# A change to a kernel

A Trainium2 kernel in raw Bass. Each change is traced through the code before it is run; then its result is given, and at the end why.

## The inputs

From the reference program:

~~~python
kernel_name = 'mk_decoder_postln_d1_seqx_r8_e9cbe8'
~~~

The reference program's inputs, by name, type and shape:

~~~text
x: float32 [8, 128, 128]
ctx_1024: float32 [8, 128, 128]
L0_attn_qkv_w: float32 [384, 128]
L0_attn_qkv_b: float32 [384]
L0_attn_proj_w: float32 [128, 128]
L0_attn_proj_b: float32 [128]
L0_attn_rel_emb: float32 [16, 199, 8]
L0_xattn_wq: float32 [128, 128]
L0_xattn_wk: float32 [128, 128]
L0_xattn_wv: float32 [128, 128]
L0_xattn_wo: float32 [128, 128]
L0_ffn_router_w: float32 [64, 128]
L0_ffn_correction_bias: float32 [64]
L0_ffn_up_w: float32 [64, 128, 64]
L0_ffn_down_w: float32 [64, 64, 128]
L0_ffn_shared_up_w: float32 [128, 256]
L0_ffn_shared_down_w: float32 [256, 128]
~~~

## The kernel

This version passes the check below. Parts that the changes do not touch are left out, as marked.

~~~python
from contextlib import ExitStack
import concourse.bass as bass
from concourse import mybir
F32 = mybir.dt.float32
BF16 = mybir.dt.bfloat16
F16 = mybir.dt.float16
F32R = mybir.dt.float32r
ALU = mybir.AluOpType
ACT = mybir.ActivationFunctionType
AX = mybir.AxisListType
NB, L, D = 8, 128, 128
H, HD = 16, 8
NG, GH = 4, 4
# ... lines 14 to 18 left out
SCALE = float(HD) ** -0.5
EPS = 1e-5
TINY = 1e-18
E, TOPK, EG, TOPG = 64, 8, 8, 4
ES = E // EG
IM = 64
NPAIR = E // 2
NSH = 2
ROUTE_SCALE = 2.5
HB = 4
HT = HB * L
NV = HD + 1
NU = NB * NG
# ... lines 32 to 38 stand in the diff
ROOT_SETS = NPAIR // ROOTS
LD = 4
# ... lines 41 to 56 stand in the diff
REST2 = 2 * NB
BS, BX, BP, BO, BM, BN = (1, 4, 0), 2, 3, 5, 6, 7
BH = (0, 1, 3, 4)
PREP_BANKS = [0, 1, 2, 3, 4, 6, 7]
TASKS = (["w_self", "x0", "x1", "q0", "q1", "rel", "k0", "k1", "v0", "v1", "w_cross", "ctx0", "ctx1",
          "vc0", "vc1", "w_router"]
         + [f"bias{n}" for n in range(L // 4)]
         + ["kc0", "kc1"])
def by_vector(task):
    if task.startswith("bias"):
# ... lines 67 to 71 left out
def piece(n):
    size = 2 * E * IM // NB
    return n // (NB // 2), slice(n % (NB // 2) * size, (n % (NB // 2) + 1) * size)
# ... lines 75 to 84 left out
def decoder_layer(nc, x, ctx_in, qkv_w, qkv_b, proj_w, proj_b, rel_emb, wq, wk, wv, wo,
                  router_w, corr, up_w, down_w, sh_up, sh_down, out):
    with ExitStack() as ctx:
        def sb(name, shape, dt=F32):
            return ctx.enter_context(nc.sbuf_tensor(name, shape, dt))
        def sem(name):
            return ctx.enter_context(nc.semaphore(name))
        ps = [ctx.enter_context(nc.psum_tensor(f"bank{n}", [128, 512], F32)) for n in range(8)]
        with ExitStack() as first:
            def sb1(name, shape, dt=F32):
                return first.enter_context(nc.sbuf_tensor(name, shape, dt))
# ... lines 96 to 102 left out
        w_hi = sb("w_hi", [128, 2, E * IM], F32R)
        w_lo = sb("w_lo", [128, 2, E * IM], F32R)
        x2_hi = sb("x2_hi", [128, NB * L], F32R)
        x2_lo = sb("x2_lo", [128, NB * L], F32R)
        sh_hi = sb("sh_hi", [128, 2, NSH * 128], F32R)
        sh_lo = sb("sh_lo", [128, 2, NSH * 128], F32R)
        with ExitStack() as second:
            def sb2(name, shape, dt=F32):
                return second.enter_context(nc.sbuf_tensor(name, shape, dt))
            incoming = sb2("incoming", [128, 2, 2 * E * IM // NB])
            probs = sb2("probs", [128, 3, 512])
            probs_t = sb2("probs_t", [128, 3, 512])
            k_bd2 = sb2("k_bd2", [128, NG, GH, L], F32R)
            q_stk2 = sb2("q_stk2", [128, NG, L], F32R)
            x1_t = sb2("x1_t", [128, 2, L])
            behind = sb2("behind", [128, 256])
            k_bd0 = sb2("k_bd0", [128, NG, GH, L], F32R)
            k_bd1 = sb2("k_bd1", [128, NG, GH, L], F32R)
            q_stk0 = sb2("q_stk0", [128, NG, L], F32R)
            q_stk1 = sb2("q_stk1", [128, NG, L], F32R)
# ... lines 123 to 127 left out
        ident = sb("ident", [128, 128])
# ... lines 129 to 138 left out
        qkvb_perm = sb("qkvb_perm", [2, D])
# ... lines 140 to 144 left out
        shared = sb("shared", [128, 2, NSH * 128])
# ... lines 146 to 151 left out
        k_bd = (k_bd0, k_bd1, k_bd2)
# ... lines 153 to 158 left out
        q_dram, qc_dram = (nc.dram_tensor(f"{n}_dram", (2, D, NB * L), F32, kind="Internal").ap() for n in ("q", "qc"))
        k_dram, kc_dram = (nc.dram_tensor(f"{n}_dram", (REPS, D, NB * L), F32, kind="Internal").ap() for n in ("k", "kc"))
        neg_max = sb("neg_max", [128, 4, GH])
# ... lines 162 to 167 left out
        moments = sb("moments", [128, 2, 2])
        ln_var = sb("ln_var", [128, 2, 1])
        rstd = sb("rstd", [128, 2, 1])
        eps_col = sb("eps_col", [128, 1])
# ... lines 172 to 192 left out
        comb_ln, root0, root_inv, root_sum = r_one, biased, erep, masked
# ... lines 194 to 207 left out
        ident_made = sem("ident_made")
        masks_made = sem("masks_made")
        consts_made = sem("consts_made")
        pads_made = sem("pads_made")
        xb_made = sem("xb_made")
# ... lines 213 to 219 stand in the diff
        q_split = sem("q_split")
        qc_split = sem("qc_split")
        k_kept = sem("k_kept")
        q_kept = sem("q_kept")
# ... lines 224 to 249 left out
        bias_ordered = sem("bias_ordered")
        bias_col = sem("bias_col")
# ... lines 252 to 256 left out
        mom_ready = sem("mom_ready")
        x_norm = sem("x_norm")
        exp_read = sem("exp_read")
        comb_ready = sem("comb_ready")
# ... lines 261 to 267 stand in the diff
        out_a = sem("out_a")
        a_chain = sem("a_chain")
        exp_done = sem("exp_done")
        pt_out_a = sem("pt_out_a")
        ot_out = sem("ot_out")
        ont_out = sem("ont_out")
        rstd_ready = sem("rstd_ready")
        xt_out = sem("xt_out")
# ... lines 276 to 278 left out
        scaled_ready = sem("scaled_ready")
        y_out_t = sem("y_out_t")
        yrstd_ready = sem("yrstd_ready")
        stored = sem("stored")
# ... lines 283 to 292 stand in the diff
            sp.dma_start(w_raw[:, 3, :], proj_w).then_inc(ld["w2"], 16)
            for f in range(2):
                sp.dma_start(x_tok[:, f * HB:(f + 1) * HB, :],
                             x[f * HB:(f + 1) * HB].rearrange("b i d -> i b d")).then_inc(ld[f"x{f}"], 16)
# ... lines 297 to 308 left out
            sp.dma_start(shared[:, 0, :], sh_up).then_inc(ld["sup"], 16)
            sp.dma_start(shared[:, 1, :].rearrange("p (c d) -> p c d", c=NSH),
                         sh_down.rearrange("(c i) d -> i c d", c=NSH)).then_inc(ld["sdn"], 16)
            def keep(store, parts, what, cols, kept):
                for part in parts:
                    sp.dma_start(store[part, :, cols], what[:, cols]).then_inc(kept, 16)
            def gather(B):
                b, r = B % NB, B % RING
                cols = slice(b * L, (b + 1) * L)
                if B >= RING:
                    sp.wait_ge(scores_ready, NG * (B - RING + 1))
                queries, keys = (q_dram, k_dram) if B < NB else (qc_dram, kc_dram)
                for rep in range(2):
                    sp.dma_start(q_stk[r][rep * 64:(rep + 1) * 64, :, :].bitcast(F32),
                                 queries[:, :, cols].rearrange("s (d h g) t -> (s d h) g t", h=GH, g=NG))\
                        .then_inc(stack_here[r], 16)
                for h4 in range(GH):
                    sp.dma_start(k_bd[r][h4::GH, :, h4, :].bitcast(F32),
                                 keys[:, :, cols].rearrange("s (d h g) t -> h (s d) g t", h=GH, g=NG)[h4])\
# ... lines 328 to 334 stand in the diff
                                 up_w[cols.start // IM:cols.stop // IM].rearrange("e d i -> d e i"))\
                        .then_inc(ld[f"piece{n % 2}"], 16)
                else:
                    sp.dma_start(incoming[:, n % 2, :].rearrange("p (c d) -> p c d", d=D),
                                 down_w.rearrange("(c e) i d -> (e i) c d", e=2)[:, cols.start // D:cols.stop // D])\
                        .then_inc(ld[f"piece{n % 2}"], 16)
# ... lines 341 to 351 left out
            sp.wait_ge(zeroed, 2)
            gather(0)
            gather(1)
            sp.wait_ge(zeroed, 3)
# ... lines 356 to 358 left out
            for B in range(RING, 2 * NB):
# ... lines 360 to 369 left out
                if 0 <= B - 7 < NB:
                    b = B - 7
                    cols = slice(b * L, (b + 1) * L)
                    sp.wait_ge(qc_split, 2 * (b + 1))
                    keep(qc_dram, (0,), q_hi, cols, qc_kept[b % 2])
                    keep(qc_dram, (1,), q_lo, cols, qc_kept[b % 2])
                if 2 <= B - 7 < NB:
                    load_piece(B - 7)
            for f in range(2):
# ... lines 379 to 385 stand in the diff
                for m in range(ROOT_SETS):
                    n = f * ROOT_SETS + m
                    if n >= ROOT_RING:
                        sp.wait_ge(scaled_ready, units_before(n - ROOT_RING + 1))
                    some = root_dram[2 * ROOTS * m:2 * ROOTS * (m + 1), cols].rearrange("(c e) t -> e c t", e=2)
# ... lines 391 to 399 left out
        def _(pool):
            chain = [0]
            def link(ins):
                chain[0] += 1
                ins.then_inc(pool_chain, 1)
                pool.wait_ge(pool_chain, chain[0])
            link(nc.gpsimd.memset(ident[:, :], 0.0))
            nc.gpsimd.affine_select(out=ident[:, :], in_=ident[:, :], compare_op=ALU.not_equal, fill=1.0,
                                    base=0, pattern=[[-1, 128]], channel_multiplier=1).then_inc(ident_made, 1)
            pool.wait_ge(ident_made, 1)
            nc.gpsimd.tensor_copy(identb[:, :], ident[:, :]).then_inc(pads_made, 1)
            nc.gpsimd.memset(tiny_col[:, :], TINY).then_inc(pads_made, 1)
            nc.gpsimd.memset(rel_t[:, :], 0.0).then_inc(pads_made, 1)
            nc.gpsimd.memset(v_aug[:, :, :, :, HD:NV], 1.0).then_inc(pads_made, 1)
            link(nc.gpsimd.memset(rel_mask[:, :], 0.0))
            link(nc.gpsimd.affine_select(out=rel_mask[:, :], in_=rel_mask[:, :], compare_op=ALU.is_ge, fill=-NEG,
# ... lines 416 to 423 stand in the diff
            nc.gpsimd.memset(eps_col[:, :], EPS).then_inc(consts_made, 1)
            nc.gpsimd.memset(gscore[:, :, 8:16], -3.0e38).then_inc(consts_made, 1)
            nc.gpsimd.memset(glist[:, :, TOPG:8], -3.0e38).then_inc(consts_made, 1)
            pool.wait_ge(spread_ready, 2)
            pool.wait_ge(q_high, 1)
            nc.gpsimd.tensor_tensor(q_lo[:, :].bitcast(F32R), q_t[:, :], q_hi[:, :], ALU.subtract).then_inc(q_split, 1)
            pool.wait_ge(k_high, 1)
            nc.gpsimd.tensor_tensor(k_t[:, :].bitcast(F32R), k_t[:, :], k_hi[:, :], ALU.subtract).then_inc(k_split, 1)
# ... lines 432 to 435 left out
            nc.gpsimd.tensor_tensor(x_tok[:, :, :], x_tok[:, :, :],
                                    pb_row[:, :].unsqueeze(1).broadcast_to([128, NB, D]), ALU.add).then_inc(xb_made, 1)
            pool.wait_ge(task_done, TASKS.index(f"bias{L // 4 - 1}") + 1)
            nc.gpsimd.memset(k_bd2[:, :, :, :].bitcast(F32), 0.0).then_inc(zeroed, 1)
# ... lines 440 to 443 left out
            nc.gpsimd.tensor_tensor(kc_t[:, :].bitcast(F32R), kc_t[:, :], k_hi[:, :], ALU.subtract).then_inc(k_split, 1)
            for B in range(2 * NB):
                if 0 <= B - 5 < NB:
                    b = B - 5
                    cols = slice(b * L, (b + 1) * L)
# ... lines 449 to 451 left out
                    nc.gpsimd.tensor_copy(q_hi[:, cols].bitcast(F32R), q_t[:, cols]).then_inc(qc_split, 1)
                    pool.wait_ge(qc_split, 2 * b + 1)
                    nc.gpsimd.tensor_tensor(q_lo[:, cols].bitcast(F32R), q_t[:, cols], q_hi[:, cols], ALU.subtract)\
                        .then_inc(qc_split, 1)
                if B >= NB:
                    b = B - NB
                    if b == 0:
                        pool.wait_ge(ld["sup"], 16)
                        pool.wait_ge(ld["sdn"], 16)
# ... lines 461 to 473 stand in the diff
                        cols = slice(b * L, (b + 1) * L)
                        pool.wait_ge(xt_out, NB + b + 1)
                        nc.gpsimd.tensor_tensor(x2_lo[:, cols], x2_t[:, cols], x2_hi[:, cols],
                                                ALU.subtract).then_inc(x2_split, 1)
                if k >= 0:
# ... lines 479 to 481 left out
                    nc.gpsimd.tensor_tensor(unit_lo[:, k % R], unit[:, k % 3], unit_hi[:, k % R],
                                            ALU.subtract).then_inc(lo_ready, 1)
        @block.tensor
        def _(pe):
# ... lines 486 to 491 left out
            def transposes(task, blocks, rows=128):
                start(task)
                for n, src in enumerate(blocks):
                    cols = src.shape[0]
                    last = nc.tensor.transpose(bank_of(task)[:, n * 128:n * 128 + cols], src, ident[0:cols, 0:cols])
# ... lines 497 to 506 left out
                                            start=True, stop=True)
                last.then_inc(task_done, 1)
            pe.wait_ge(ident_made, 1)
# ... lines 510 to 521 stand in the diff
            pe.wait_ge(out_a, out_count("x1", False))
            project("q1", w_t[:, 0, :], x_t, 1)
            pe.wait_ge(rel_ordered, 1)
            transposes("rel", [rel_perm[:, 0, :], rel_perm[:, 1, :]])
# ... lines 526 to 541 left out
            for n in range(L // 4):
                start(f"bias{n}")
                if n % 8 == 0:
                    pe.wait_ge(spread_ready, n // 8 + 1)
                for m in range(4):
                    i = 4 * n + m
                    last = nc.tensor.matmul(bank_of(f"bias{n}")[:, m * 128:(m + 1) * 128],
# ... lines 549 to 563 left out
            def scores(U):
                B, g = U // NG, U % NG
                b, r, bank = B % NB, B % RING, ps[BS[U % 3]]
# ... lines 567 to 570 left out
                if g == 0:
                    pe.wait_ge(stack_here[r], 16 * (2 + GH) * (B // RING + 1))
                if U < NU:
                    for h4 in range(GH):
                        row = head_of(g, h4) * NB + b
                        nc.tensor.matmul(bank[:, h4 * L:(h4 + 1) * L], pos[:, row, :], ident[:, :],
                                         start=(h4 == 0), stop=False, is_transpose=True, skip_group_check=True)
                else:
                    nc.tensor.matmul(bank[:, :].rearrange("p (h j) -> p h j", h=GH), identb[:, :],
                                     causal[:, :].unsqueeze(1).broadcast_to([128, GH, L]), start=True, stop=False,
# ... lines 581 to 586 left out
            def transpose_probs(U):
# ... lines 588 to 590 left out
                for h4 in range(GH):
                    last = nc.tensor.transpose(ps[BP][:, h4 * L:(h4 + 1) * L],
                                               probs[:, U % 3, h4 * L:(h4 + 1) * L], ident[:, :])
                last.then_inc(probst_ready, 1)
            def values_of(U):
                B, g = U // NG, U % NG
# ... lines 597 to 599 left out
                for h4 in range(GH):
                    last = nc.tensor.matmul(ps[BO][32 * h4:32 * h4 + NV, g * L:(g + 1) * L],
# ... lines 602 to 604 left out
            def back(B):
                pe.wait_ge(ot_out, B + 1)
                if B >= 1:
                    pe.wait_ge(on_ready, B)
                for g in range(NG):
                    last = nc.tensor.transpose(ps[BM][:, g * 128:(g + 1) * 128], o_t[:, B % 2, g * 128:(g + 1) * 128],
                                               ident[:, :])
# ... lines 612 to 620 stand in the diff
                pe.wait_ge(qc_out, B + 1) if B < NB else pe.wait_ge(logit_exp, B - NB + 1)
            def output_projection(B):
# ... lines 623 to 646 stand in the diff
                else:
                    nc.tensor.matmul(ps[BX][:, 0:E], x2_t[:, b * L:(b + 1) * L], rw_t[:, :],
# ... lines 649 to 656 stand in the diff
            def expert_up(k):
                f, c = k // CH, k % CH - NSH
                if k >= len(BH):
                    pe.wait_ge(scaled_ready, k - len(BH) + 1)
# ... lines 661 to 667 stand in the diff
                    w = [t[:, 0, c * 128:(c + 1) * 128] for t in (w_hi, w_lo)]
                else:
                    w = [t[:, 0, (c + NSH) * 128:(c + NSH + 1) * 128] for t in (sh_hi, sh_lo)]
                product(ps[BH[k % len(BH)]][:, :], w, [t[:, f * HT:(f + 1) * HT] for t in (x2_hi, x2_lo)],
                        True, True).then_inc(h_ready, 1)
            def expert_down(k):
# ... lines 674 to 679 left out
                if c >= 0:
                    w = [t[:, 1, c * 128:(c + 1) * 128] for t in (w_hi, w_lo)]
                else:
                    w = [t[:, 1, (c + NSH) * 128:(c + NSH + 1) * 128] for t in (sh_hi, sh_lo)]
                product(ps[(BO, BN)[f]][:, :], w, (unit_hi[:, k % R], unit_lo[:, k % R]), c == -NSH,
                        c == NPAIR - 1).then_inc(down_done, 1)
            def turn_y(f):
# ... lines 687 to 691 left out
                for n in range(HB):
                    last = nc.tensor.transpose(ps[BM][:, n * D:(n + 1) * D], y_t[:, n * L:(n + 1) * L], ident[:, :])
                last.then_inc(yback_ready, 1)
            for s in range(STEPS):
                k = s - MOE0
                if s < STAGES:
                    scores(s)
                if 0 <= k < 2 * CH:
# ... lines 700 to 711 stand in the diff
                if k == CH + LD + 2:
                    turn_y(0)
                if LD <= k:
                    expert_down(k - LD)
            turn_y(1)
        @block.scalar
        def _(act):
            chain = [0]
            def link(ins):
                chain[0] += 1
                ins.then_inc(a_chain, 1)
                act.wait_ge(a_chain, chain[0])
            act.preload_act_table_set("natural_log_exp_and_others")
# ... lines 725 to 730 stand in the diff
            link(nc.scalar.copy(qkvb_col[:, :], ps[5][:, 0:2]))
            nc.scalar.activation(q_t[:, 0:HT], done("q0"), ACT.Identity, bias=qkvb_col[:, 0:1]).then_inc(out_a, 1)
            nc.scalar.activation(q_t[:, HT:], done("q1"), ACT.Identity, bias=qkvb_col[:, 0:1]).then_inc(out_a, 1)
            link(nc.scalar.mul(kb_col[:, :], qkvb_col[:, 1:2], SCALE))
            for f in range(2):
                nc.scalar.activation(k_t[:, f * HT:(f + 1) * HT], done(f"k{f}"), ACT.Identity, bias=kb_col[:, :],
                                     scale=SCALE).then_inc(out_a, 1)
# ... lines 738 to 751 left out
            for n in range(L // 4):
                if not by_vector(f"bias{n}"):
                    nc.scalar.copy(pos[:, :, 4 * n:4 * n + 4],
                                   done(f"bias{n}").rearrange("p (i r) -> p r i", i=4)).then_inc(out_a, 1)
            act.wait_ge(k_kept, 16 * REPS)
            nc.scalar.mul(kc_t[:, 0:HT], done("kc0"), SCALE).then_inc(out_a, 1)
            nc.scalar.mul(kc_t[:, HT:], done("kc1"), SCALE).then_inc(out_a, 1)
            act.wait_ge(consts_made, 4)
            def exps(U):
# ... lines 761 to 763 left out
                for h4 in range(GH):
                    last = nc.scalar.activation(probs[:, U % 3, h4 * L:(h4 + 1) * L],
                                                ps[BS[U % 3]][:, h4 * L:(h4 + 1) * L], ACT.Exp,
                                                bias=neg_max[:, U % 4, h4:h4 + 1])
                last.then_inc(exp_done, 1)
            def probs_out(U):
# ... lines 770 to 772 left out
                nc.scalar.copy(probs_t[:, U % 3, :], ps[BP][:, :]).then_inc(pt_out_a, 1)
            def outputs_out(B):
                act.wait_ge(pv_done, NG * (B + 1))
                if B >= 2:
                    act.wait_ge(back_ready, B - 1)
                nc.scalar.copy(o_t[:, B % 2, :], ps[BO][:, :]).then_inc(ot_out, 1)
            def turned_out(B):
                act.wait_ge(ont_ready, B + 1)
# ... lines 781 to 789 stand in the diff
                b = B % NB
                if 2 <= B < NB:
                    act.wait_ge(q_ready, B - 1)
                if B == NB:
                    act.wait_ge(task_done, len(TASKS))
                dst = x1_t[:, b % 2, :] if B < NB else x2_t[:, b * L:(b + 1) * L]
                if B >= NB:
                    nc.scalar.copy(x2_hi[:, b * L:(b + 1) * L], ps[BN][:, 0:D])
                nc.scalar.copy(dst, ps[BN][:, 0:D]).then_inc(xt_out, 1)
            def queries_out(B):
                b = B % NB
                if B < NB:
                    act.wait_ge(q_ready, b + 1)
                    if b == 0:
                        act.wait_ge(q_split, 1)
                    nc.scalar.copy(q_t[:, b * L:(b + 1) * L], ps[BX][:, 0:L]).then_inc(qc_out, 1)
                else:
                    act.wait_ge(logit_ready, b + 1)
                    if b in (HB, HB + 2):
                        act.wait_ge(exp_read, (b - HB) // 2 + 1)
                    nc.scalar.activation(r_exp[:, b % HB, :], ps[BX][:, 0:E], ACT.Exp, scale=-1.0)\
                        .then_inc(logit_exp, 1)
            def weights_out(f):
# ... lines 813 to 815 left out
                        act.wait_ge(qc_kept[n], 16 * 2 * (NB // 2))
                nc.scalar.copy(root_t[:, f * HT:(f + 1) * HT], ps[BN][0:E, :]).then_inc(ct_out, 1)
            def first_roots(q):
                seqs = BATCHES[q][0]
# ... lines 820 to 826 stand in the diff
                    act.wait_ge(lo_ready, k - 2)
                if k >= R:
                    act.wait_ge(down_done, k - R + 1)
                nc.scalar.activation(unit[:, k % 3], scaled[:, k % 3], ACT.Square)
                nc.scalar.activation(unit_hi[:, k % R], scaled[:, k % 3], ACT.Square).then_inc(hi_ready, 1)
            def y_copy(f):
# ... lines 833 to 835 left out
                nc.scalar.copy(y_t[:, :], ps[(BO, BN)[f]][:, :]).then_inc(y_out_t, 1)
            def y_deviation(f):
                act.wait_ge(ymom_ready, f + 1)
                link(nc.scalar.activation(y_ln[:, :], y_mom[:, :, 1], ACT.Ln, bias=eps_col[:, :]))
# ... lines 840 to 861 stand in the diff
                    y_deviation(0)
            y_copy(1)
            y_deviation(1)
        @block.vector
        def _(dve):
            chain = [0]
            def link(ins):
                chain[0] += 1
                ins.then_inc(v_chain, 1)
                dve.wait_ge(v_chain, chain[0])
            def mark(ins):
                chain[0] += 1
                ins.then_inc(v_chain, 1)
            def settle():
                if chain[0]:
                    dve.wait_ge(v_chain, chain[0])
# ... lines 878 to 880 left out
            nc.vector.memset(ps[BO][:, :], 0.0).then_inc(bank_zero, 1)
            dve.wait_ge(ident_made, 1)
            nc.vector.tensor_reduce(head_mask[:, :], ident[:, :].rearrange("p (d h) -> p h d", h=H), AX.X, ALU.add).then_inc(heads_made, 1)
            dve.wait_ge(ld["qkvb"], 16)
            nc.vector.tensor_copy(qkvb_perm[:, :].rearrange("p (d h) -> p h d", h=H),
                                  qkvb_raw[:, :].rearrange("p (h d) -> p h d", h=H))\
                .then_inc(bias_ordered, 1)
# ... lines 888 to 902 left out
            def spread_queries(c):
                if c >= 2:
                    dve.wait_ge(task_done, TASKS.index(f"bias{8 * (c - 1) - 1}") + 1)
# ... lines 906 to 910 left out
            def values_out(half):
                nc.vector.tensor_tensor(v_aug[:, 0, half * HB:(half + 1) * HB, :, 0:HD],
                                        done(f"v{half}").rearrange("p (b h d) -> p b h d", b=HB, h=H),
                                        vb_row[:, :].rearrange("p (h d) -> p h d", h=H).unsqueeze(1)
                                        .broadcast_to([128, HB, H, HD]), ALU.add).then_inc(out_v, 1)
            def bias_out(n):
                nc.vector.tensor_tensor(pos[:, :, 4 * n:4 * n + 4], done(f"bias{n}").rearrange("p (i r) -> p r i", i=4),
                                        rel_mask[:, 4 * n:4 * n + 4].unsqueeze(1).broadcast_to([128, H * NB, 4]),
# ... lines 919 to 929 left out
            for n in range(L // 4):
# ... lines 931 to 934 left out
                if by_vector(f"bias{n}"):
                    bias_out(n)
            def maxima(U):
# ... lines 938 to 940 left out
                nc.vector.tensor_reduce(neg_max[:, U % 4, :], ps[BS[U % 3]][:, :].rearrange("p (h j) -> p h j", h=GH),
                                        AX.X, ALU.max, negate=True).then_inc(max_ready, 1)
            def probs_out(U):
# ... lines 944 to 946 left out
                nc.vector.tensor_copy(probs_t[:, U % 3, :], ps[BP][:, :]).then_inc(pt_out_v, 1)
            def normalise(B):
                dve.wait_ge(back_ready, B + 1)
                if B >= 2:
                    dve.wait_ge(ont_ready, B - 1)
                o = ps[BM][:, :].rearrange("p (h c) -> p h c", h=H)
                link(nc.vector.reciprocal(rden[:, B % 2, :], o[:, :, HD]))
                nc.vector.tensor_tensor(o_norm[:, B % 2, :].rearrange("p (h g d) -> p g h d", h=GH, g=NG),
                                        o[:, :, 0:HD].rearrange("p (g h) d -> p g h d", g=NG),
                                        rden[:, B % 2, :].rearrange("p (g h) -> p g h", g=NG).unsqueeze(3)
                                        .broadcast_to([128, NG, GH, HD]), ALU.mult).then_inc(on_ready, 1)
            def residual(B):
                dve.wait_ge(proj_ready, B + 1)
                if B == 0:
                    dve.wait_ge(xb_made, 1)
                base = (x_tok if B < NB else x1_tok)[:, B % NB, :]
                link(nc.vector.tensor_tensor(res[:, B % 2, :], ps[BX][:, 0:D], base, ALU.add))
                link(nc.vector.bn_stats(stats[:, B % 2, :], res[:, B % 2, :]))
                nc.vector.bn_aggr(moments[:, B % 2, :], stats[:, B % 2, :]).then_inc(mom_ready, 1)
            def layer_norm(B):
                dve.wait_ge(rstd_ready, B + 1)
                dst = (x1_tok if B < NB else x2_tok)[:, B % NB, :]
                nc.vector.tensor_scalar(dst, res[:, B % 2, :], moments[:, B % 2, 0:1], rstd[:, B % 2, :],
                                        ALU.subtract, ALU.mult).then_inc(x_norm, 1)
            def route(q, part):
                seqs = BATCHES[q][0]
                size, first = len(seqs), seqs[0] % HB
                all_n = slice(first, first + size)
                settle()
                if part == 0:
                    dve.wait_ge(logit_exp, seqs[-1] + 1)
                    dve.wait_ge(ld["corr"], 16)
                    nc.vector.tensor_scalar(r_one[:, all_n, :], r_exp[:, all_n, :], 1.0, None, ALU.add)\
                        .then_inc(exp_read, 1)
                    dve.wait_ge(exp_read, q + 1)
                    mark(nc.vector.reciprocal(score[:, all_n, :], r_one[:, all_n, :]))
                if part == 1:
                    mark(nc.vector.tensor_tensor(biased[:, all_n, :], score[:, all_n, :],
                                                 corr_row[:, :].unsqueeze(1).broadcast_to([128, size, E]), ALU.add))
                if 2 <= part < 6:
                    members = range(first + (part - 2) * size // 4, first + (part - 1) * size // 4)
# ... lines 988 to 992 left out
                if part == 6:
                    link(nc.vector.tensor_tensor(gscore[:, all_n, 0:EG],
                                                 top_in[:, all_n, :, 0], top_in[:, all_n, :, 1], ALU.add))
                    for n in range(first, first + size):
                        last = nc.vector.max(gtop[:, n, :], gscore[:, n, 0:EG])
                    link(last)
                    mark(nc.vector.tensor_copy(glist[:, all_n, 0:TOPG], gtop[:, all_n, 0:TOPG]))
                if part == 7:
# ... lines 1001 to 1003 left out
                if part == 8:
                    link(nc.vector.tensor_tensor(gkeep[:, all_n, :], grep[:, all_n, 0:EG],
                                                 gscore[:, all_n, 0:EG], ALU.not_equal))
                    mark(nc.vector.tensor_tensor(
                        masked[:, all_n, :].rearrange("p n (g e) -> p (n g) e", g=EG),
                        biased[:, all_n, :].rearrange("p n (g e) -> p (n g) e", g=EG),
                        gkeep[:, all_n, :].rearrange("p n g -> p (n g)").unsqueeze(2)
                        .broadcast_to([128, size * EG, ES]),
                        ALU.mult))
                if part == 9:
# ... lines 1014 to 1016 left out
                if part == 10:
                    for n in range(first, first + size):
                        last = nc.vector.match_replace(erep[:, n, :], etop[:, n, :], masked[:, n, :], 3.0e38)
                    link(last)
                    mark(nc.vector.tensor_tensor(chosen[:, all_n, :], erep[:, all_n, :], masked[:, all_n, :],
                                                 ALU.not_equal))
                if part == 11:
                    link(nc.vector.tensor_tensor(weight[:, all_n, :], score[:, all_n, :], chosen[:, all_n, :],
                                                 ALU.mult))
                    link(nc.vector.tensor_reduce(wsum[:, all_n], weight[:, all_n, :], AX.X, ALU.add))
                    link(nc.vector.tensor_scalar(wsum1[:, all_n], wsum[:, all_n], 1e-20, None, ALU.add))
                    mark(nc.vector.reciprocal(wrec[:, all_n], wsum1[:, all_n]))
                if part == 12:
                    if q >= 2:
                        dve.wait_ge(root_newton, q)
                    for n in range(first, first + size):
                        last = nc.vector.tensor_scalar(comb[:, n, :], weight[:, n, :], wrec[:, n:n + 1], ROUTE_SCALE,
                                                       ALU.mult, ALU.mult)
# ... lines 1035 to 1041 stand in the diff
                                                 ALU.add))
                    if q >= 2:
# ... lines 1044 to 1057 stand in the diff
                if k >= 3:
                    dve.wait_ge(hi_ready, k - 2)
                h = ps[BH[k % len(BH)]][:, :]
                if c >= 0:
                    n = f * ROOT_SETS + c // ROOTS
                    dve.wait_ge(roots_here[n % ROOT_RING], 32 * (n // ROOT_RING + 1))
                    ins = nc.vector.scalar_tensor_tensor(scaled[:, k % 3], h, 0.0, roots[:, n % ROOT_RING, c % ROOTS],
# ... lines 1065 to 1068 left out
            def y_residual(f, part):
                if part == 1:
                    for n in range(HB):
                        last = nc.vector.bn_stats(y_stats[:, n, :], y_res[:, n, :])
                    link(last)
# ... lines 1074 to 1080 left out
                link(nc.vector.tensor_tensor(y_res[:, :, :].rearrange("p n d -> p (n d)"), ps[BM][:, :],
                                             x2_tok[:, f * HB:(f + 1) * HB, :].rearrange("p n d -> p (n d)"), ALU.add))
            def y_norm(f):
                dve.wait_ge(yrstd_ready, f + 1)
                for n in range(HB):
                    last = nc.vector.tensor_scalar(y_out[:, f * HB + n, :], y_res[:, n, :], y_mom[:, n, 0:1],
                                                   y_rstd[:, n:n + 1], ALU.subtract, ALU.mult)
# ... lines 1088 to 1108 stand in the diff
                    y_residual(0, 1)
                if k == CH + LD + 6:
                    y_norm(0)
            y_residual(1, 0)
# ... lines 1113 to 1132 left out
~~~

## The check

Each version is built for the chip and then run in the instruction-level simulator with its race detector on. The run must end, and the outputs must be finite and agree with the reference within bounds. A version can fail by a data race, a semaphore race, a deadlock, NaN or inf, wrong values, a read of memory that it has not written, or a refusal by the build. The simulator fills memory that was never written with NaN and refuses most reads of bytes that still belong to an earlier tile.

## Change 1, to the kernel above

~~~diff
--- before.py
+++ after.py
@@ -32,7 +32,6 @@
 STAGES = 2 * NU
 LT = 2
 LV = LT + 1
-M = LV + NG + 1
 MOE0 = STAGES + LV
 CH = NPAIR + NSH
 ROOTS, ROOT_RING = 2, 5
@@ -41,16 +40,19 @@
 STEPS = MOE0 + 2 * CH + LD
 R = LD + 1
 PARTS = 14
-BACK, TURN, PROJ, TOKENS, USE = 0, 2, 4, 8, 10
-NORM = 7
-BATCHES = [(range(0, 2), 2), (range(2, 4), 3.5), (range(4, 6), 1.2), (range(6, 8), 1.2)]
-ROUTE0 = [NG * (NB + seqs[-1]) + M + USE + 2 for seqs, _ in BATCHES]
-ROUTE0[3] += NG
+GATHERED, BACK, TURN, PROJ, LOG, TOKENS, USE = 7, 8, 9, 10, 11, 12, 13
+BATCHES = [(range(0, 2), 1.25), (range(2, 4), 2.5), (range(4, 6), 1.2), (range(6, 8), 1.2)]
+ROUTE0 = [NG * (NB + seqs[-1]) + USE + 1 for seqs, _ in BATCHES]
+ROUTE0[3] += 3
 def part_step(q, part):
     return ROUTE0[q] + int(min(part, PARTS - 2) / BATCHES[q][1]) + (part == PARTS - 1)
 ROOTS_AT = [part_step(q, PARTS - 1) for q in range(len(BATCHES))]
 CT = [ROOTS_AT[1], ROOTS_AT[3] + 1]
-BY_POOL = 2
+def at_step(s, offset):
+    B, rest = divmod(s - offset, NG)
+    return B if rest == 0 and 0 <= B < 2 * NB else None
+def issued(s, offset):
+    return max(0, min((s - offset) // NG + 1, 2 * NB))
 REPS = 4
 ROWS = REPS * HD
 RING = 3
@@ -213,7 +215,7 @@
         pool_chain = sem("pool_chain")
         shared_high = sem("shared_high")
         w_high = sem("w_high")
-        w_split_p = sem("w_split_p")
+        w_split = sem("w_split")
         lo_ready = sem("lo_ready")
         zeroed = sem("zeroed")
         k_split = sem("k_split")
@@ -261,7 +263,6 @@
         root_ready = sem("root_ready")
         root_newton = sem("root_newton")
         hi_ready = sem("hi_ready")
-        w_split_v = sem("w_split_v")
         x2_split = sem("x2_split")
         ymom_ready = sem("ymom_ready")
         y_done = sem("y_done")
@@ -283,10 +284,6 @@
         block = ctx.enter_context(nc.Block())
         def bank_of(task):
             return ps[PREP_BANKS[TASKS.index(task) % len(PREP_BANKS)]]
-        def wait_split(eng, n):
-            eng.wait_ge(w_split_v, min(n + 1, BY_POOL))
-            if n >= BY_POOL:
-                eng.wait_ge(w_split_p, n + 1 - BY_POOL)
         @block.sync
         def _(sp):
             sp.dma_start(w_raw[:, 0:3, :], qkv_w.rearrange("(c r) d -> r c d", r=128)).then_inc(ld["w"], 16)
@@ -328,7 +325,7 @@
                         .then_inc(stack_here[r], 16)
             def load_piece(n):
                 if n >= 2:
-                    wait_split(sp, n - 2)
+                    sp.wait_ge(w_split, n - 1)
                 way, cols = piece(n)
                 if way == 0:
                     sp.dma_start(incoming[:, n % 2, :].rearrange("p (e i) -> p e i", i=IM),
@@ -379,7 +376,7 @@
                 cols = slice(f * HT, (f + 1) * HT)
                 sp.wait_ge(ct_out, f + 1)
                 if f == 0:
-                    wait_split(sp, NB - 1)
+                    sp.wait_ge(w_split, NB)
                     sp.wait_ge(pv_done, STAGES)
                 sp.dma_start(root_dram[:, cols], root_t[:, cols]).then_inc(roots_kept, 16)
                 sp.wait_ge(roots_kept, 16 * (f + 1))
@@ -416,8 +413,6 @@
                                          base=MAX_REL - 1, pattern=[[1, L]], channel_multiplier=-1))
             nc.gpsimd.affine_select(out=rel_mask[:, :], in_=rel_mask[:, :], compare_op=ALU.is_ge, fill=-NEG,
                                     base=MAX_REL - 1, pattern=[[-1, L]], channel_multiplier=1).then_inc(masks_made, 1)
-            nc.gpsimd.memset(k_bd0[:, :, :, :].bitcast(F32), 0.0).then_inc(zeroed, 1)
-            nc.gpsimd.memset(k_bd1[:, :, :, :].bitcast(F32), 0.0).then_inc(zeroed, 1)
             link(nc.gpsimd.memset(causal[:, :], 0.0))
             nc.gpsimd.affine_select(out=causal[:, :], in_=causal[:, :], compare_op=ALU.is_ge, fill=CAUSAL,
                                     base=0, pattern=[[-1, L]], channel_multiplier=1).then_inc(consts_made, 1)
@@ -461,13 +456,14 @@
                         pool.wait_ge(scores_ready, NU)
                         pool.wait_ge(kc_kept, 16 * REPS)
                         nc.gpsimd.tensor_copy(sh_hi[:, :, :], shared[:, :, :]).then_inc(shared_high, 1)
+                        pool.wait_ge(shared_high, 1)
+                        nc.gpsimd.tensor_tensor(sh_lo[:, :, :], shared[:, :, :], sh_hi[:, :, :], ALU.subtract)
                     way, cols = piece(b)
                     pool.wait_ge(ld[f"piece{b % 2}"], 16 * (b // 2 + 1))
                     nc.gpsimd.tensor_copy(w_hi[:, way, cols], incoming[:, b % 2]).then_inc(w_high, 1)
-                    if b >= BY_POOL:
-                        pool.wait_ge(w_high, b + 1)
-                        nc.gpsimd.tensor_tensor(w_lo[:, way, cols], incoming[:, b % 2], w_hi[:, way, cols],
-                                                ALU.subtract).then_inc(w_split_p, 1)
+                    pool.wait_ge(w_high, b + 1)
+                    nc.gpsimd.tensor_tensor(w_lo[:, way, cols], incoming[:, b % 2], w_hi[:, way, cols],
+                                            ALU.subtract).then_inc(w_split, 1)
             for k in range(-1, 2 * CH):
                 if k in (-1, REST2):
                     for b in range(0 if k < 0 else HB, HB if k < 0 else NB):
@@ -510,12 +506,12 @@
             pe.wait_ge(ld["w"], 16)
             pe.wait_ge(ld["w2"], 16)
             transposes("w_self", [w_raw[:, n, :] for n in range(4)])
-            pe.wait_ge(bias_ordered, 1)
-            nc.tensor.transpose(ps[5][:, 0:2], qkvb_perm[:, :], ident[0:2, 0:2]).then_inc(bias_col, 1)
             pe.wait_ge(ld["x0"], 16)
             transposes("x0", [x_tok[:, b, :] for b in range(HB)])
             pe.wait_ge(ld["x1"], 16)
             transposes("x1", [x_tok[:, b, :] for b in range(HB, NB)])
+            pe.wait_ge(bias_ordered, 1)
+            nc.tensor.transpose(ps[5][:, 0:2], qkvb_perm[:, :], ident[0:2, 0:2]).then_inc(bias_col, 1)
             pe.wait_ge(out_v, out_count("w_self", True))
             pe.wait_ge(out_a, out_count("x0", False))
             project("q0", w_t[:, 0, :], x_t, 0)
@@ -612,9 +608,9 @@
                 last.then_inc(back_ready, 1)
             def turn_outputs(B):
                 pe.wait_ge(on_ready, B + 1)
-                if B >= 2:
-                    pe.wait_ge(xt_out, B - 1)
-                if NG * B + M + TURN >= CT[0]:
+                if B >= 1:
+                    pe.wait_ge(xt_out, B)
+                if NG * B + TURN >= CT[0]:
                     pe.wait_ge(ct_out, 1)
                 nc.tensor.transpose(ps[BN][:, 0:128], o_norm[:, B % 2, :], ident[:, :]).then_inc(ont_ready, 1)
             def read_tokens(B):
@@ -623,24 +619,22 @@
                 pe.wait_ge(ont_out, B + 1)
                 if B >= 1:
                     pe.wait_ge(mom_ready, B)
-                if B >= 2:
-                    read_tokens(B - 2)
+                if B >= 1:
+                    read_tokens(B - 1)
                 w = w_t[:, 3, :] if B < NB else wc_t[:, 3, :]
                 nc.tensor.matmul(ps[BX][:, 0:D], on_t[:, B % 2, :], w, start=True, stop=True)\
                     .then_inc(proj_ready, 1)
             def turn_tokens(B):
                 pe.wait_ge(x_norm, B + 1)
                 src = (x1_tok if B < NB else x2_tok)[:, B % NB, :]
-                pe.wait_ge(ont_out, min(B + 2, 2 * NB))
-                if NG * B + M + TOKENS >= CT[0]:
+                pe.wait_ge(ont_out, B + 1)
+                if NG * B + TOKENS >= CT[0]:
                     pe.wait_ge(ct_out, 1)
                 nc.tensor.transpose(ps[BN][:, 0:D], src, ident[:, :]).then_inc(xt_ready, 1)
             def use_tokens(B):
                 b = B % NB
                 pe.wait_ge(xt_out, B + 1)
-                pe.wait_ge(mom_ready, min(B + 2, 2 * NB))
-                if B == 2 * NB - 1:
-                    read_tokens(B - 1)
+                pe.wait_ge(mom_ready, B + 1)
                 if B < NB:
                     nc.tensor.matmul(ps[BX][:, 0:L], wc_t[:, 0, :], x1_t[:, b % 2, :], start=True, stop=True)\
                         .then_inc(q_ready, 1)
@@ -649,8 +643,8 @@
                                      start=True, stop=True).then_inc(logit_ready, 1)
             def turn_weights(f):
                 pe.wait_ge(root_ready, 2 * (f + 1))
-                pe.wait_ge(ont_out, min((CT[f] - 1 - M - TURN) // NG + 1, 2 * NB))
-                pe.wait_ge(xt_out, min((CT[f] - 1 - M - TOKENS) // NG + 1, 2 * NB))
+                pe.wait_ge(ont_out, issued(CT[f] - 1, TURN))
+                pe.wait_ge(xt_out, issued(CT[f] - 1, TOKENS))
                 for n in range(HB):
                     last = nc.tensor.transpose(ps[BN][0:E, n * L:(n + 1) * L], root[:, n, :], ident[:, :])
                 last.then_inc(ct_ready, 1)
@@ -661,7 +655,7 @@
                 if c == -NSH:
                     pe.wait_ge(x2_split, (f + 1) * HB)
                 if k == 0:
-                    wait_split(pe, NB - 1)
+                    pe.wait_ge(w_split, NB)
                     pe.wait_ge(exp_done, STAGES)
                     wait_probs(STAGES - 1)
                 if c >= 0:
@@ -700,12 +694,18 @@
                     expert_up(k)
                 if s in CT:
                     turn_weights(CT.index(s))
-                for m, part in ((M + BACK, back), (M + TURN, turn_outputs), (M + PROJ, output_projection),
-                                (M + TOKENS, turn_tokens), (M + USE, use_tokens)):
-                    if (s - m) % NG == 0 and 0 <= (s - m) // NG < 2 * NB:
-                        part((s - m) // NG)
+                if at_step(s, BACK) is not None:
+                    back(at_step(s, BACK))
+                if at_step(s, PROJ) is not None:
+                    output_projection(at_step(s, PROJ))
+                if at_step(s, USE) is not None:
+                    use_tokens(at_step(s, USE))
                 if 0 <= s - LT < STAGES:
                     transpose_probs(s - LT)
+                if at_step(s, TURN) is not None:
+                    turn_outputs(at_step(s, TURN))
+                if at_step(s, TOKENS) is not None:
+                    turn_tokens(at_step(s, TOKENS))
                 if 0 <= s - LV < STAGES and (s - LV) % 2 == 1:
                     values_of(s - LV - 1)
                     values_of(s - LV)
@@ -725,6 +725,10 @@
             def done(task):
                 act.wait_ge(task_done, TASKS.index(task) + 1)
                 return bank_of(task)[:, :]
+            act.wait_ge(ident_made, 1)
+            for keys in (k_bd0, k_bd1):
+                nc.scalar.mul(keys[:, :, :, :].rearrange("p g h j -> p (g h) j"),
+                              ident[:, :].unsqueeze(1).broadcast_to([128, NG * GH, L]), 0.0).then_inc(zeroed, 1)
             nc.scalar.copy(x_t[:, 0:HT], done("x0")).then_inc(out_a, 1)
             nc.scalar.copy(x_t[:, HT:], done("x1")).then_inc(out_a, 1)
             act.wait_ge(bias_col, 1)
@@ -781,9 +785,13 @@
                 if B >= 2:
                     act.wait_ge(proj_ready, B - 1)
                 nc.scalar.copy(on_t[:, B % 2, :], ps[BN][:, 0:128]).then_inc(ont_out, 1)
+            def log_variance(B):
+                act.wait_ge(mom_ready, B + 1)
+                chain[0] += 1
+                nc.scalar.activation(ln_var[:, B % 2], moments[:, B % 2, 1:2], ACT.Ln, bias=eps_col[:, :])\
+                    .then_inc(a_chain, 1)
             def deviation(B):
-                act.wait_ge(mom_ready, B + 1)
-                link(nc.scalar.activation(ln_var[:, B % 2], moments[:, B % 2, 1:2], ACT.Ln, bias=eps_col[:, :]))
+                act.wait_ge(a_chain, chain[0])
                 nc.scalar.activation(rstd[:, B % 2], ln_var[:, B % 2], ACT.Exp, scale=-0.5).then_inc(rstd_ready, 1)
             def tokens_out(B):
                 act.wait_ge(xt_ready, B + 1)
@@ -820,7 +828,8 @@
                 at = slice(seqs[0] % HB, seqs[0] % HB + len(seqs))
                 act.wait_ge(comb_ready, q + 1)
                 link(nc.scalar.activation(comb_ln[:, at, :], comb[:, at, :], ACT.Ln, bias=tiny_col[:, :]))
-                nc.scalar.activation(root0[:, at, :], comb_ln[:, at, :], ACT.Exp, scale=0.5).then_inc(root_newton, 1)
+                nc.scalar.activation(root0[:, at, :], comb_ln[:, at, :], ACT.Exp, scale=0.5)
+                nc.scalar.activation(root_inv[:, at, :], comb_ln[:, at, :], ACT.Exp, scale=-0.5).then_inc(root_newton, 1)
             def squares(k):
                 act.wait_ge(scaled_ready, k + 1)
                 if k >= 3:
@@ -840,22 +849,28 @@
                 nc.scalar.activation(y_rstd[:, :], y_ln[:, :], ACT.Exp, scale=-0.5).then_inc(yrstd_ready, 1)
             for s in range(STEPS):
                 k = s - MOE0
-                for m, part in ((M - 1, outputs_out), (M + TURN + 1, turned_out), (M + TOKENS + 1, tokens_out),
-                                (M + USE + 1, queries_out)):
-                    if (s - m) % NG == 0 and 0 <= (s - m) // NG < 2 * NB:
-                        part((s - m) // NG)
+                if at_step(s, LOG) is not None:
+                    log_variance(at_step(s, LOG))
+                if at_step(s, GATHERED) is not None:
+                    outputs_out(at_step(s, GATHERED))
                 if s in ROOTS_AT:
                     first_roots(ROOTS_AT.index(s))
                 if s in CT:
                     weights_out(CT.index(s))
                 if 0 <= s - LT < STAGES and not probs_by_vector(s - LT):
                     probs_out(s - LT)
+                if at_step(s, TURN) is not None:
+                    turned_out(at_step(s, TURN))
+                if at_step(s, LOG) is not None:
+                    deviation(at_step(s, LOG))
+                if at_step(s, TOKENS) is not None:
+                    tokens_out(at_step(s, TOKENS))
+                if at_step(s, USE) is not None:
+                    queries_out(at_step(s, USE))
                 if s < STAGES:
                     exps(s)
                 if 0 <= k < 2 * CH:
                     squares(k)
-                if (s - M - PROJ - 1) % NG == 0 and 0 <= (s - M - PROJ - 1) // NG < 2 * NB:
-                    deviation((s - M - PROJ - 1) // NG)
                 if k == CH + LD:
                     y_copy(0)
                 if k == CH + LD + 5:
@@ -1035,7 +1050,6 @@
                     last.then_inc(comb_ready, 1)
                 if part == 13:
                     dve.wait_ge(root_newton, q + 1)
-                    link(nc.vector.reciprocal(root_inv[:, all_n, :], root0[:, all_n, :]))
                     link(nc.vector.tensor_tensor(root_sum[:, all_n, :], comb[:, all_n, :], root_inv[:, all_n, :],
                                                  ALU.mult))
                     link(nc.vector.tensor_tensor(root_inv[:, all_n, :], root_sum[:, all_n, :], root0[:, all_n, :],
@@ -1044,14 +1058,6 @@
                         dve.wait_ge(ct_ready, 1)
                     nc.vector.scalar_tensor_tensor(root[:, all_n, :], root_inv[:, all_n, :], 0.5, chosen[:, all_n, :],
                                                    ALU.mult, ALU.mult).then_inc(root_ready, 1)
-            def split_weights(n):
-                dve.wait_ge(w_high, n + 1)
-                if n == 0:
-                    dve.wait_ge(shared_high, 1)
-                    nc.vector.tensor_tensor(sh_lo[:, :, :], shared[:, :, :], sh_hi[:, :, :], ALU.subtract)
-                way, cols = piece(n)
-                nc.vector.tensor_tensor(w_lo[:, way, cols], incoming[:, n % 2], w_hi[:, way, cols],
-                                        ALU.subtract).then_inc(w_split_v, 1)
             def units(k):
                 f, c = k // CH, k % CH - NSH
                 dve.wait_ge(h_ready, k + 1)
@@ -1088,21 +1094,22 @@
                 last.then_inc(y_done, 1)
             for s in range(STEPS):
                 k = s - MOE0
-                for m, part in ((M + BACK + 1, normalise), (M + PROJ + 1, residual), (M + NORM, layer_norm)):
-                    if (s - m) % NG == 0 and 0 <= (s - m) // NG < 2 * NB:
-                        part((s - m) // NG)
                 if s < STAGES:
                     maxima(s)
+                if at_step(s, PROJ) is not None:
+                    residual(at_step(s, PROJ))
                 if 0 <= s - LT < STAGES and probs_by_vector(s - LT):
                     probs_out(s - LT)
+                if at_step(s, BACK) is not None:
+                    normalise(at_step(s, BACK))
+                if at_step(s, LOG) is not None:
+                    layer_norm(at_step(s, LOG))
                 if 0 <= k < 2 * CH:
                     units(k)
                 for q in range(len(BATCHES)):
                     for part in range(PARTS):
                         if s == part_step(q, part):
                             route(q, part)
-                if (s - NG * NB - 2) % NG == 0 and 0 <= (s - NG * NB - 2) // NG < BY_POOL:
-                    split_weights((s - NG * NB - 2) // NG)
                 if k == CH + LD + 3:
                     y_residual(0, 0)
                 if k == CH + LD + 4:
~~~

### Trace

1. The diff, in order.
- Constants: `M` goes. New offsets are GATHERED 7, BACK 8, TURN 9, PROJ 10, LOG 11, TOKENS 12, USE 13. `BATCHES`, `ROUTE0`, `at_step` and `issued` are new or changed.
- Semaphores: `w_split` replaces `w_split_p` and `w_split_v`. `wait_split` goes, and the sync and PE waits follow.
- Pool: the memsets of `k_bd0`/`k_bd1` go. Pool now makes `sh_lo` and all eight `w_lo` pieces.
- PE preparation: the bias transpose into `ps[5]` moves behind x1.
- PE helpers: the waits on `xt_out`, `ont_out`, `mom_ready` and `read_tokens` change for banks BN and BX.
- ACT: it zeroes `k_bd0`/`k_bd1`. `log_variance` is split off from `deviation`. `root_inv` is now made by ACT.
- DVE: the reciprocal and `split_weights` go.
- The PE, ACT and DVE step loops are reordered.

2. Zeroing. Could `scalar.mul(ident, 0.0)` read too early? `act.wait_ge(ident_made, 1)` stands in front. The output is [128, 16, 128], matching NG*GH = 16 by L = 128. SBUF to SBUF is legal for ScalarE. `zeroed` gets 2 from ACT and a third from Pool's `k_bd2` memset. Could Pool's increment stand in for one of ACT's in `sp.wait_ge(zeroed, 2)`? Pool first waits for the last bias task, whose inputs come through `out_a`, and ACT raises that only after both muls in its strict FIFO. The order holds.

3. Bias transpose. `ps[5]` is not in `PREP_BANKS`. ACT copies x0 and x1 before `act.wait_ge(bias_col, 1)`, while PE issues x0, x1 and then the transpose, so no loop forms there.

4. Weight splits. Piece 0: Pool copies to `w_hi`, waits `w_high` >= 1, writes `w_lo` and raises `w_split` to 1. `load_piece(2)` waits for 1, and `load_piece(7)` waits for 6, that is piece 5, which last used the same half of `incoming`. PE at k = 0 waits for 8. `sh_lo` has no increment, but each Pool core handles its partitions in order, so the later `w_split` covers it. `sh_hi` is awaited through `shared_high`. Nothing remains open in the visible lines.

5. `root_inv` is `erep`. Does ACT overwrite it while DVE reads it? `first_roots(q)` waits `comb_ready` q+1, raised in part 12, after part 10 read `erep`. Both activations read the `comb_ln` that `link` has awaited, and `root_newton` sits on the second, behind the first in FIFO. Slices are disjoint between neighbouring batches.

6. Route schedule in numbers.
- `ROUTE0` = 4*(8+1)+14 = 50, 4*11+14 = 58, 4*13+14 = 66, and 4*15+14+3 = 77.
- Part 12: 50+int(9.6) = 59, 58+int(4.8) = 62, 66+10 = 76, 77+10 = 87.
- Part 13: 60, 63, 77, 88.
- So `ROOTS_AT` = [60, 63, 77, 88] and `CT` = [63, 89].

7. An early step, s = 11. `at_step(11, LOG)` = 0. ACT runs `log_variance(0)`, then `deviation(0)`. DVE runs `layer_norm(0)`, which waits `rstd_ready` >= 1. DVE's `residual(0)` was at s = 10. PE's `turn_tokens(0)` is at s = 12. The chain runs forward.

8. Step s = 63 has `s in CT`, `s in ROOTS_AT` and a LOG step together, since 63-11 = 52 and 52/4 = 13, so `at_step(63, LOG)` = 13. ACT's order at that step is `log_variance(13)`, `outputs_out(14)` (63-7 = 56), `first_roots(1)`, `weights_out(0)`, a possible `probs_out`, then `deviation(13)`. DVE's order is `maxima(63)`, a possible `probs_out`, `layer_norm(13)`, then `route(1, 13)` at the end.

9. Can ACT pass `weights_out(0)` before `deviation(13)`? It copies `ps[BN][0:E, :]`, which PE's `turn_weights(0)` fills before `.then_inc(ct_ready, 1)`. The first lines of `weights_out` are left out, but the copy is only correct after that fill. On the PE side, `turn_weights(0)` begins with `pe.wait_ge(root_ready, 2 * (f + 1))`, here 2. Printed increments of `root_ready` come only from part 13, one per batch: q = 0 at step 60 gives 1, and q = 1 at step 63 gives 2.

10. Does DVE reach `route(1, 13)`? Before it in program order stands `layer_norm(13)`, with `dve.wait_ge(rstd_ready, B + 1)`, here 14. Each `deviation` raises `rstd_ready` by one. Those for B = 0..12 were issued at steps 11, 15, ..., 59, so the count is 13. The fourteenth is `deviation(13)` at ACT step 63, behind `weights_out(0)`.

11. The cycle: ACT `weights_out(0)` needs PE's transposes. PE `turn_weights(0)` needs `root_ready` 2. DVE `route(1, 13)` is queued behind `layer_norm(13)`. `layer_norm(13)` needs `rstd_ready` 14. ACT `deviation(13)` is queued behind `weights_out(0)`. The Trainium skill (PSUM page) gives ScalarE and VectorE queues as strict FIFO, and each engine has one instruction stream, so no member can overtake.

12. Was this coincidence present in the old constants? There M = 8, `ROUTE0[1]` = 44+8+12 = 64, and part 13 fell at 64+3+1 = 68. Old `layer_norm` steps were 15+4B, and 68-15 = 53 is not a multiple of 4. The old `deviation` offset was 13, and 68-13 = 55 is not either. So `CT[0]` held no such pair, and the alignment is new.

13. The second turn, s = 89: 89-11 = 78 is not a multiple of 4, and `root_ready` 4 comes from part 13 of q = 3 at step 88. No cycle there. BN and BX sharing: at s = 13, `use_tokens(0)` waits `xt_out` 1 and `mom_ready` 1. `turn_outputs(1)` waits `xt_out` 1 and `output_projection(1)` calls `read_tokens(0)`. The single-bank reuse is ordered.

14. Weighing: the waits examined in steps 2 to 5 close. The cycle at step 63 does not depend on timing, since every edge is program order or a semaphore count; only the `ct_ready` wait inside `weights_out` is unprinted, and leaving it out would itself be a race. The forecast is a deadlock at step 63.

Verdict before the run: it deadlocks (chance of passing: 4 in 100).

### Result

The version deadlocked.

~~~text
DeadlockException: Deadlock detected!
simulate(): machine quiescent with 11 timeline(s) still parked — deadlock:
  Core 0: PE waits for DVE, DVE waits for ACT, ACT waits for PE.
  Core 0: PE is stuck at I-2171 (EventSemaphore, just before kernel.py:649): root_ready (Sem180) is 1 and must be >= 2. DVE I-4721 (TensorScalarPtr, kernel.py:1059) would add 1, but comes 4 instructions after I-4714, where DVE is stuck; 2 more instructions would add to it.
  Core 0: DVE is stuck at I-4714 (TensorScalarPtr, kernel.py:984): rstd_ready (Sem192) is 13 and must be >= 14. ACT I-3597 (Activation, kernel.py:795) would add 1, but comes 4 instructions after I-3591, where ACT is stuck; 2 more instructions would add to it.
  Core 0: ACT is stuck at I-3591 (EventSemaphore, just before kernel.py:825): ct_ready (Sem154) is 0 and must be >= 1. PE I-2175 (Matmult, kernel.py:649) would add 1, but comes 4 instructions after I-2171, where PE is stuck; 1 more instruction would add to it.
  Core 0: SP is stuck at I-247 (EventSemaphore, just before kernel.py:381): ct_out
~~~

## Trying a fix

Step 11 found it: `root_ready` 1 of 2, `rstd_ready` 13 of 14 and `ct_ready` 0 of 1 are its PE, DVE and ACT edges. Delaying `CT[0]` one step, as `CT[1]` does, also frees `transpose_probs(61)`; moving `weights_out` alone would not.

~~~diff
--- before.py
+++ after.py
@@ -48,5 +48,5 @@
     return ROUTE0[q] + int(min(part, PARTS - 2) / BATCHES[q][1]) + (part == PARTS - 1)
 ROOTS_AT = [part_step(q, PARTS - 1) for q in range(len(BATCHES))]
-CT = [ROOTS_AT[1], ROOTS_AT[3] + 1]
+CT = [ROOTS_AT[1] + 1, ROOTS_AT[3] + 1]
 def at_step(s, offset):
     B, rest = divmod(s - offset, NG)
~~~

With `CT[0]` = 64, `deviation(13)`, `layer_norm(13)` and `route(1, 13)` precede the turn. `issued(63, TURN)` is 14 and `issued(63, TOKENS)` is 13, both reached earlier; `turn_tokens(13)`, also at step 64, waits for `ct_out` 1, which `weights_out(0)` raises before `tokens_out(13)`. The roots are first needed at step 69. The remaining risk is a race in the reordered engine loops that the deadlock hid. Chance of passing: 83 in 100.

The patched version passed the check.

The run confirms that the first weight turn one step later ends the deadlock and that no race shows; the patched version was not run on a chip. The patch cures the fault and gives up only one step of the earlier turn. That `weights_out` alone would not do rests on the left-out `probs_out` wait; no run tested it. Another place, untried: `weights_out` behind `deviation` on ACT, with `turn_weights` behind `transpose_probs` on PE.

## Why change 1 failed

The rule is in-order issue per engine plus semaphore counts that only a later instruction can raise. It comes from the code and the message, and the Trainium skill's PSUM page calls the ScalarE and VectorE queues strict FIFO.

Before the change, by the offsets in step 12, each `deviation` came two steps before its `layer_norm`, and by step 68 no `transpose_probs` was left to issue. A chip running the failing program would hang too, since no timing breaks the cycle (not run).

The trace in hindsight. Steps 8 to 11 decided it, and they hold: the coincidence at step 63 and the cycle of ACT, PE and DVE. Step 9 rested on left-out opening lines of `weights_out`; the message settles that ACT waits there for `ct_ready`. The patched version settles that the closed doubts about zeroing, the weight splits and `root_inv` raise nothing in the check.

To carry over. When step offsets or batch rates of a software pipeline are retuned, recompute every step at which a one-off task meets a periodic one, and follow the order inside that step on each engine together with the semaphore counts, because a placement that was safe before can close a cycle.
